# Causal masking for the row maxima of the attention scores: half the units moved from a TensorE mask matmul to a VectorE add-and-max

A Trainium2 kernel in raw Bass, reviewed for correctness before it was run.

## The reference

~~~python
import numpy as np
import jax
import jax.numpy as jnp
def _softmax(x, axis=-1):
    return jax.nn.softmax(x, axis=axis)
def _gelu(x):
    return jax.nn.gelu(x, approximate=True)
def _silu(x):
    return jax.nn.silu(x)
def _sigmoid(x):
    return jax.nn.sigmoid(x)
def _layernorm(x, axis=-1, eps=1e-05):
    m = jnp.mean(x, axis=axis, keepdims=True)
    v = jnp.var(x, axis=axis, keepdims=True)
    return (x - m) / jnp.sqrt(v + eps)
def _scatter_add(tgt, idx, src, axis=0):
    return tgt.at[idx].add(src)
def _segment_sum(src, seg, n):
    return jax.ops.segment_sum(src, seg, n)
kernel_name = 'mk_lm_tower_d1_tok_ids1024_r4_47531c'
def setup_inputs(seed: int=0):
    np.random.seed(seed)
    _w = jnp.asarray
    def _rec_inputs():
        import jax
        import jax.numpy as jnp
        _rk = jax.random.key(seed)
        x = jax.random.randint(jax.random.fold_in(_rk, 1), (32, 128), 0, 12564, jnp.int32)
        return x
    x = _rec_inputs()
    def _L0_tok_setup():
        import jax, jax.numpy as jnp
        import numpy as np
        VOCAB = 50257
        DIM = 256
        PADDING_IDX = 0
        key = jax.random.key(seed)
        k_w, k_ids = jax.random.split(key)
        weight = jax.random.normal(k_w, (VOCAB, DIM), dtype=jnp.float32)
        weight = weight.at[PADDING_IDX].set(0.0)
        input_ids = jax.random.randint(k_ids, (16, 512), 0, VOCAB, dtype=jnp.int64)
        return {'weight': weight, 'input_ids': input_ids}
    _L0_tok_all = _L0_tok_setup()
    _L0_tok_in = {k: v for k, v in _L0_tok_all.items() if k in ('weight',)}
    del _L0_tok_all
    def _L0_attn_setup():
        import jax, jax.numpy as jnp
        import numpy as np
        D_MODEL = 256
        NUM_HEADS = 16
        BATCH = 2
        SEQ = 512
        def _trunc_normal(key, shape, std):
            return jax.random.truncated_normal(key, -3.0, 3.0, shape, dtype=jnp.float32) * std
        key = jax.random.key(seed)
        kx, kq, kk, kv, ko = jax.random.split(key, 5)
        std = (2.0 / (D_MODEL + D_MODEL)) ** 0.5
        return {'X': jax.random.normal(kx, (BATCH, SEQ, D_MODEL), dtype=jnp.float32), 'q_proj': _trunc_normal(kq, (D_MODEL, D_MODEL), std), 'k_proj': _trunc_normal(kk, (D_MODEL, D_MODEL), std), 'v_proj': _trunc_normal(kv, (D_MODEL, D_MODEL), std), 'o_proj': _trunc_normal(ko, (D_MODEL, D_MODEL), std)}
    _L0_attn_all = _L0_attn_setup()
    _L0_attn_in = {k: v for k, v in _L0_attn_all.items() if k in ('q_proj', 'k_proj', 'v_proj', 'o_proj')}
    del _L0_attn_all
    def _L0_ffn_setup():
        import jax, jax.numpy as jnp
        import numpy as np
        CAPACITY_FACTOR = 1.25
        key = jax.random.key(seed)
        k1, k2, k3, k4 = jax.random.split(key, 4)
        B, T, D, F, E = (4, 1024, 256, 1024, 8)
        s = 0.02
        return {'x': jax.random.normal(k1, (B, T, D), dtype=jnp.float32), 'wg': jax.random.normal(k2, (D, E), dtype=jnp.float32) * s, 'W1': jax.random.normal(k3, (E, D, F), dtype=jnp.float32) * s, 'b1': jnp.zeros((E, F), dtype=jnp.float32), 'W2': jax.random.normal(k4, (E, F, D), dtype=jnp.float32) * s, 'b2': jnp.zeros((E, D), dtype=jnp.float32)}
    _L0_ffn_all = _L0_ffn_setup()
    _L0_ffn_in = {k: v for k, v in _L0_ffn_all.items() if k in ('wg', 'W1', 'b1', 'W2', 'b2')}
    del _L0_ffn_all
    return {'x': x, 'L0_tok_weight': _L0_tok_in['weight'], 'L0_attn_q_proj': _L0_attn_in['q_proj'], 'L0_attn_k_proj': _L0_attn_in['k_proj'], 'L0_attn_v_proj': _L0_attn_in['v_proj'], 'L0_attn_o_proj': _L0_attn_in['o_proj'], 'L0_ffn_wg': _L0_ffn_in['wg'], 'L0_ffn_W1': _L0_ffn_in['W1'], 'L0_ffn_b1': _L0_ffn_in['b1'], 'L0_ffn_W2': _L0_ffn_in['W2'], 'L0_ffn_b2': _L0_ffn_in['b2']}
def reference(x, L0_tok_weight, L0_attn_q_proj, L0_attn_k_proj, L0_attn_v_proj, L0_attn_o_proj, L0_ffn_wg, L0_ffn_W1, L0_ffn_b1, L0_ffn_W2, L0_ffn_b2):
    import jax
    import jax.numpy as jnp
    def _L0_tok_ref(weight, input_ids):
        import jax, jax.numpy as jnp
        import numpy as np
        VOCAB = 50257
        DIM = 256
        PADDING_IDX = 0
        return jnp.take(weight, input_ids, axis=0)
    def _L0_attn_ref(X, q_proj, k_proj, v_proj, o_proj):
        import jax, jax.numpy as jnp
        import numpy as np
        D_MODEL = 256
        NUM_HEADS = 16
        BATCH = 2
        SEQ = 512
        def _trunc_normal(key, shape, std):
            return jax.random.truncated_normal(key, -3.0, 3.0, shape, dtype=jnp.float32) * std
        B, S, D = X.shape
        H = NUM_HEADS
        d_k = D // H
        q_w = q_proj.reshape(H, d_k, D)
        k_w = k_proj.reshape(H, d_k, D)
        v_w = v_proj.reshape(H, d_k, D)
        o_w = o_proj.reshape(D, H, d_k).transpose(1, 0, 2)
        q = jnp.einsum('hkd,bsd->bhsk', q_w, X)
        k = jnp.einsum('hkd,bsd->bhsk', k_w, X)
        v = jnp.einsum('hkd,bsd->bhsk', v_w, X)
        scale = 1.0 / jnp.sqrt(jnp.asarray(d_k, dtype=X.dtype))
        scores = jnp.einsum('bhqk,bhsk->bhqs', q, k) * scale
        causal = jnp.tril(jnp.ones((S, S), dtype=bool))
        scores = jnp.where(causal, scores, jnp.asarray(-jnp.inf, dtype=scores.dtype))
        attn = jax.nn.softmax(scores, axis=-1)
        attn_out = jnp.einsum('bhqs,bhsk->bhqk', attn, v)
        return jnp.einsum('hdv,bhsv->bsd', o_w, attn_out)
    def _L0_ffn_ref(x, wg, W1, b1, W2, b2):
        import jax, jax.numpy as jnp
        import numpy as np
        CAPACITY_FACTOR = 1.25
        B, T, D = x.shape
        E = wg.shape[1]
        N = B * T
        capacity = int(N / E * CAPACITY_FACTOR) + 1
        xf = x.reshape(N, D)
        logits = xf @ wg
        scores = jax.nn.softmax(logits, axis=-1)
        top1 = jnp.argmax(scores, axis=-1)
        combine_w = jnp.take_along_axis(scores, top1[:, None], axis=1)[:, 0]
        oh = jax.nn.one_hot(top1, E, dtype=jnp.int32)
        rank = jnp.take_along_axis(jnp.cumsum(oh, axis=0), top1[:, None], axis=1)[:, 0] - 1
        valid = rank < capacity
        trash = E * capacity
        slot = jnp.where(valid, top1 * capacity + rank, trash)
        buf = jnp.zeros((E * capacity + 1, D), dtype=x.dtype).at[slot].set(xf)
        eb = buf[:E * capacity].reshape(E, capacity, D)
        h = jax.nn.gelu(jnp.einsum('ecd,edf->ecf', eb, W1) + b1[:, None, :], approximate=False)
        y = jnp.einsum('ecf,efd->ecd', h, W2) + b2[:, None, :]
        yf = y.reshape(E * capacity, D)
        gathered = yf[jnp.minimum(slot, E * capacity - 1)]
        out_flat = jnp.where(valid[:, None], gathered, 0.0) * combine_w[:, None]
        return out_flat.reshape(B, T, D)
    h = _L0_tok_ref(L0_tok_weight, x)
    h = h + _L0_attn_ref(_layernorm(h, axis=-1), L0_attn_q_proj, L0_attn_k_proj, L0_attn_v_proj, L0_attn_o_proj)
    h = h + _L0_ffn_ref(_layernorm(h, axis=-1), L0_ffn_wg, L0_ffn_W1, L0_ffn_b1, L0_ffn_W2, L0_ffn_b2)
    return h
_drawn_inputs = setup_inputs
def setup_inputs(seed=0):
    import zlib
    import numpy as np
    out = dict(_drawn_inputs(seed))
    spreads = {'L0_ffn_b1': (0.0, 0.8), 'L0_ffn_b2': (0.0, 0.423)}
    factors = {'L0_ffn_W1': 2.767}
    for name, (base, spread) in spreads.items():
        noise = np.random.default_rng([zlib.crc32(name.encode()), seed]).standard_normal(out[name].shape)
        drawn = base * np.exp(spread * noise) if base else spread * noise
        out[name] = jnp.asarray(drawn.astype(out[name].dtype))
    for name, factor in factors.items():
        out[name] = (out[name] * factor).astype(out[name].dtype)
    return out
~~~

## The kernel before

This version passed the check below.

Parts that the change does not touch are left out, as marked.

~~~python
from contextlib import ExitStack
import concourse.bass as bass
from concourse import mybir
P = 128
F32 = mybir.dt.float32
F32R = mybir.dt.float32r
BF16 = mybir.dt.bfloat16
U32 = mybir.dt.uint32
I32 = mybir.dt.int32
ALU = mybir.AluOpType
ACT = mybir.ActivationFunctionType
AX_X = mybir.AxisListType.X
EPS = 1e-5
MASKED = -1e30
RING = 4
UNITS = 8
AHEAD = 6
ROW = 260
class Turn:
    def __init__(self, n, off, period):
        self.n, self.off, self.period = n, off, period
        self.slot = off % period
# ... lines 23 to 30 left out
def wait(engine, semaphore, value):
    if isinstance(value, int) and value <= 0:
        return
    engine.wait_ge(semaphore, value)
def hold(engine, semaphore, value):
    wait(engine, semaphore, value)
    if not isinstance(value, int):
        engine.nop(nofuse=True)
def lm_block(nc, x, table, wq, wk, wv, wo, wg, W1, b1, W2, b2, out):
    NB, S = x.shape
    D = table.shape[1]
    E, _, F = W1.shape
    H, DK = 16, D // 16
    N = NB * S
    CAP = int(N / E * 1.25) + 1
    KC = D // P
    GB = 2
    NG = NB // GB
    GT = GB * S
    QUADS = H // 4
    PARTS = 3
    KS_ROWS = 6 * DK
    SCALE = float(DK) ** -0.5
    NT = 6
    TS = -(-CAP // NT)
    TS += TS % 2
    SL = NT * TS
    NH = SL // 2
    FC = F // P
    NOWHERE = 1 << 20
    assert S == P and TS <= P and NH <= 512
    tab = nc.dram_tensor("token_of_slot", [E * SL, 1], U32)
    rows = nc.dram_tensor("h_rows", [N, ROW], F32)
    qparts = [nc.dram_tensor(f"q_parts{i}", [PARTS, D, GT], BF16) for i in range(RING)]
    kparts = [nc.dram_tensor(f"k_parts{i}", [PARTS, D, GT], BF16) for i in range(RING)]
    outf = out.rearrange("b s d -> (b s) d")
    with ExitStack() as whole:
        def sb_in(scope):
            return lambda name, shape, dt: scope.enter_context(nc.sbuf_tensor(name, shape, dt))
        sb = sb_in(whole)
        def sem(name):
            return whole.enter_context(nc.semaphore(name))
        bank = {n: whole.enter_context(nc.psum_tensor(n, [P, 512], F32))
                for n in ("S0", "S1", "C0", "C1", "PV", "M0", "M1", "M2")}
        bS = [bank["S0"], bank["S1"]]
        bC = [bank["C0"], bank["C1"]]
        bPV, bM0, bM1, bM2 = bank["PV"], bank["M0"], bank["M1"], bank["M2"]
# ... lines 78 to 91 left out
def attention_phase(nc, sb_in, sem, v):
    x, table, wq, wk, wv, wo, wg, b1, b2 = (v[n] for n in ("x", "table", "wq", "wk", "wv", "wo", "wg", "b1", "b2"))
    NB, S, D, E, H, DK, CAP, KC, GB, NG, GT, QUADS = (
        v[n] for n in ("NB", "S", "D", "E", "H", "DK", "CAP", "KC", "GB", "NG", "GT", "QUADS"))
    PARTS, KS_ROWS, SCALE, SL, FC, NOWHERE, N = (
        v[n] for n in ("PARTS", "KS_ROWS", "SCALE", "SL", "FC", "NOWHERE", "N"))
    tab, rows, qparts, kparts, outf, idx, d_idx, NT = (
        v[n] for n in ("tab", "rows", "qparts", "kparts", "outf", "idx", "d_idx", "NT"))
    bS, bC, bPV, bM0, bM1, bM2 = (v[n] for n in ("bS", "bC", "bPV", "bM0", "bM1", "bM2"))
    identf, biases, halfneg, raw, load_experts = (
        v[n] for n in ("identf", "biases", "halfneg", "raw", "load_experts"))
    BIG = float(NOWHERE)
    with ExitStack() as scope:
        sb = sb_in(scope)
        identb = sb("identb", [P, P], BF16)
        maskb = sb("maskb", [P, 4, S], BF16)
        trib = sb("trib", [P, P], BF16)
        onesb = sb("onesb", [P, P], BF16)
# ... lines 110 to 112 left out
        limit = sb("limit", [P, E], F32)
        tid_all = sb("tid_all", [P, NB], U32)
        nowhere = sb("nowhere", [96, E * SL // 96], U32)
        wraw = raw[1][:, 0:4 * KC * D].rearrange("p (m c d) -> p m c d", m=4, c=KC)
        wh = [sb(f"wh{m}", [P, KC, D], F32R) for m in range(4)]
        wl = [sb(f"wl{m}", [P, KC, D], F32R) for m in range(4)]
        wgs = sb("wgs", [P, KC, E], F32)
        bias_raw = sb("bias_raw", [E * (FC + KC), P], F32)
        xi = sb("xi", [NB, S], I32)
        xf = sb("xf", [NB, S], F32)
        idt = sb("idt", [P, NB], U32)
        h = sb("h", [P, NB, ROW], F32)
        st1 = sb("st1", [P, GB, 6], F32)
        mv1 = sb("mv1", [P, GB, 2], F32)
        ve1 = sb("ve1", [P, GB], F32)
        rs1 = sb("rs1", [P, GB], F32)
        xn = sb("xn", [P, GB, D], F32)
        xth = sb("xth", [P, KC, GT], F32R)
        xtl = sb("xtl", [P, KC, GT], F32R)
        qp = sb("qp", [P, PARTS, KC, GT], BF16)
        kp = sb("kp", [P, PARTS, KC, GT], BF16)
        qr = sb("qr", [P, KC, GT], F32)
        kr = sb("kr", [P, KC, GT], F32)
        qs = [sb(f"qs{i}", [KS_ROWS + 1, H, GT], BF16) for i in range(RING)]
        ks = [sb(f"ks{i}", [KS_ROWS + 1, H, GT], BF16) for i in range(RING)]
        va = [sb(f"va{i}", [P, GB, H, 2 * DK], F32) for i in range(RING)]
        mx = [sb(f"mx{i}", [P, H, GB], F32) for i in range(RING)]
        nm = [sb(f"nm{i}", [GB * H, S], BF16) for i in range(RING)]
        pt = [sb(f"pt{i}", [P, 4, S], F32) for i in range(4)]
        osb = [sb(f"os{i}", [P, QUADS, S], F32) for i in range(GB)]
        rec = sb("rec", [P, GB, H], F32)
        on = sb("on", [P, GB, D], F32)
        oth = sb("oth", [P, KC, GT], F32R)
        otl = sb("otl", [P, KC, GT], F32R)
        st2 = sb("st2", [P, GB, 6], F32)
        mv2 = sb("mv2", [P, GB, 2], F32)
        ve2 = sb("ve2", [P, GB], F32)
        xn2 = sb("xn2", [P, GB, D], F32)
        x2t = sb("x2t", [P, KC, GT], F32)
        lmax = sb("lmax", [P, GB], F32)
        leq = sb("leq", [P, GB, E], F32)
        first = sb("first", [P, GB], F32)
        oh = sb("oh", [P, GB, E], BF16)
        dl = sb("dl", [P, GB, E], F32)
        ex = sb("ex", [P, GB, E], F32)
        se = sb("se", [P, GB], F32)
        cn = sb("cn", [P, GB, E], F32)
        over = sb("over", [P, GB, E], F32)
        pl = sb("pl", [P, GB, E], F32)
        pm = sb("pm", [P, GB, E], F32)
        pos = sb("pos", [P, GB], U32)
        tid = sb("tid", [P, GB], U32)
        d_x, d_w, d_c, d_init, d_ones, v_ones = (sem(n) for n in ("d_x", "d_w", "d_c", "d_init", "d_ones", "v_ones"))
        d_g = [sem(f"d_g{i}") for i in range(RING)]
        d_qw, d_kw = sem("d_qw"), sem("d_kw")
        d_q = [sem(f"d_q{i}") for i in range(RING)]
        d_k = [sem(f"d_k{i}") for i in range(RING)]
        d_sh = [sem(f"d_sh{i}") for i in range(RING)]
        d_rows, d_tab = sem("d_rows"), sem("d_tab")
        g_set, g_cst, v_cst = sem("g_set"), sem("g_cst"), sem("v_cst")
        v_xf, pe_id, v_idt, pe_w, a_wh, v_wl = (sem(n) for n in ("v_xf", "pe_id", "v_idt", "pe_w", "a_wh", "v_wl"))
        pe_bias, v_bias = sem("pe_bias"), sem("v_bias")
        pe_T, pe_Q, pe_K, pe_V, pe_S, pe_mT, pe_C, pe_PV, pe_OT, pe_oT, pe_O, pe_x2T, pe_lg, pe_rk = (
            sem("pe_" + n) for n in ("T", "Q", "K", "V", "S", "mT", "C", "PV", "OT", "oT", "O", "x2T", "lg", "rk"))
        a_xth, a_q1, a_q2, a_k1, a_k2, a_V, a_exp, a_nm, a_os, a_oth, a_x2t, a_ex = (
            sem("a_" + n) for n in ("xth", "q1", "q2", "k1", "k2", "V", "exp", "nm", "os", "oth", "x2t", "ex"))
        v_st1, v_mv1, v_ve1, v_xn, v_xtl, v_qr, v_kr, v_mx, v_rec, v_on, v_otl = (
            sem("v_" + n) for n in ("st1", "mv1", "ve1", "xn", "xtl", "qr", "kr", "mx", "rec", "on", "otl"))
        v_h1, v_st2, v_mv2, v_ve2, v_xn2, v_lmax, v_leq, v_first, v_dl, v_se, v_w = (
            sem("v_" + n) for n in ("h1", "st2", "mv2", "ve2", "xn2", "lmax", "leq", "first", "dl", "se", "w"))
        v_oh, v_cn, v_over, v_pl, v_pm, v_base, v_tid, v_pos = (
            sem("v_" + n) for n in ("oh", "cn", "over", "pl", "pm", "base", "tid", "pos"))
        p_q3, p_k3, p_sel, p_rs1, p_rs2 = (sem("p_" + n) for n in ("q3", "k3", "sel", "rs1", "rs2"))
        def group(n, off):
            if isinstance(n, int) and not 0 <= off < NG:
                return None
            return Turn(n, off, RING)
        FIRST = AHEAD + 1
        ROUNDS = (NG - 1 - FIRST) // RING
        AFTER = FIRST + RING * ROUNDS
        LAST = NG + AHEAD
        def steps(eng, step):
            for i in range(FIRST):
                step(0, i)
            with eng.Fori(0, ROUNDS) as n:
                for c in range(RING):
                    step(n, FIRST + c)
            for i in range(AFTER, LAST):
                step(0, i)
        def shift_unit(n, i, s, lag):
            d, u = divmod(s - lag, UNITS)
            return group(n, i + d), u
        S_LAG, C_LAG, PV_LAG = UNITS + 4, 2 * UNITS + 7, 3 * UNITS + 1
        def weight_columns(w, m):
            bank = (bM1, bM2, bS[0], bS[1])[m]
            if m > 1:
                return [(w[:, :, :], bank[:, :].rearrange("p (k d) -> p k d", k=KC))]
            return [(w[:, k, c * P:(c + 1) * P].rearrange("p (d j) -> p d j", d=DK),
                     bank[:, k * D:(k + 1) * D].rearrange("p (j c d) -> p c d j", c=KC, d=DK)[:, c])
                    for k in range(KC) for c in range(KC)]
        block = scope.enter_context(nc.Block())
        @block.sync
        def _(sp):
            sp.dma_start(xi[:, :], x).then_inc(d_x, 16)
            for m, w in enumerate((wq, wk, wv, wo)):
                sp.dma_start(wraw[:, m], w.rearrange("(c p) d -> p c d", p=P)).then_inc(d_w, 16)
            sp.dma_start(wgs[:, :, :], wg.rearrange("(k p) e -> p k e", p=P)).then_inc(d_c, 16)
            sp.dma_start(bias_raw[0:E * FC, :], b1.rearrange("e (c p) -> (e c) p", p=P)).then_inc(d_c, 16)
            sp.dma_start(bias_raw[E * FC:, :], b2.rearrange("e (c p) -> (e c) p", p=P)).then_inc(d_c, 16)
            sp.wait_ge(g_set, 1)
            sp.dma_start(tab[:, :].rearrange("(p n) o -> p (n o)", p=96), nowhere[:, :]).then_inc(d_init, 16)
            sp.wait_ge(v_ones, 1)
            for i in range(RING):
                sp.dma_start(ks[i][KS_ROWS:KS_ROWS + 1, :, :], onesb[0:H * GT // P, :]).then_inc(d_ones, 16)
            load_experts(sp, 0, 0)
            sp.wait_ge(pe_w, 4)
            load_experts(sp, 1, 1)
            def stacks_q(parts, stacked, done):
                at = 0
                for part, times in enumerate((3, 2, 1)):
                    sp.dma_start(stacked[at:at + times * DK, :, :],
                                 parts[part].rearrange("(d h) t -> d h t", d=DK).unsqueeze(0)
                                 .to_broadcast([times, DK, H, GT])).then_inc(done, 16)
                    at += times * DK
# ... lines 237 to 242 left out
            def step(n, i):
                g = group(n, i)
                if g:
                    hold(sp, pe_C, g.back(RING - 1).times(UNITS))
                    hold(sp, p_q3, g.times(1, 1))
                    sp.dma_start(qparts[g.slot][:, :, :].rearrange("a (p k) t -> p a (k t)", p=P),
                                 qp[:, :, :, :].rearrange("p a k t -> p a (k t)")).then_inc(d_qw, 16)
                    hold(sp, p_k3, g.times(1, 1))
                    sp.dma_start(kparts[g.slot][:, :, :].rearrange("a (p k) t -> p a (k t)", p=P),
                                 kp[:, :, :, :].rearrange("p a k t -> p a (k t)")).then_inc(d_kw, 16)
                g2 = group(n, i - 2)
                if g2:
                    hold(sp, a_nm, g2.times(1, 1))
                    hold(sp, pe_C, g2.back(RING - 1).times(UNITS))
                    sp.dma_start(qs[g2.slot][KS_ROWS:KS_ROWS + 1, :, :].rearrange("p h (b t) -> p (h b) t", b=GB),
                                 nm[g2.slot][:, :]).then_inc(d_sh[g2.slot], 16)
                if g:
                    hold(sp, d_qw, g.times(16, 16))
                    stacks_q(qparts[g.slot], qs[g.slot], d_q[g.slot])
                    hold(sp, d_kw, g.times(16, 16))
                    stacks_k(kparts[g.slot], ks[g.slot], d_k[g.slot])
                g = group(n, i - 6)
                if g:
                    hold(sp, v_w, g.times(1, 1))
                    hg = h[:, bass.ds(g.times(GB), GB), :]
                    sp.dma_start(rows[bass.ds(g.times(GT), GT), :].rearrange("(b p) c -> p b c", p=P),
# ... lines 269 to 276 left out
        def _(pool):
            pool.memset(identf[:, :], 0.0).then_inc(g_cst, 1)
            pool.memset(nowhere[:, :], NOWHERE).then_inc(g_set, 1)
            pool.memset(maskb[:, :, :], 0.0).then_inc(g_cst, 1)
            pool.memset(trib[:, :], 1.0).then_inc(g_cst, 1)
            pool.wait_ge(g_cst, 3)
            pool.affine_select(out=identf[:, :], in_=identf[:, :], compare_op=ALU.not_equal, fill=1.0, base=0,
                               pattern=[[-1, P]], channel_multiplier=1).then_inc(g_set, 1)
            pool.affine_select(out=maskb[:, :, :], in_=maskb[:, :, :], compare_op=ALU.is_ge, fill=MASKED, base=0,
                               pattern=[[0, 4], [-1, S]], channel_multiplier=1).then_inc(g_set, 1)
            pool.affine_select(out=trib[:, :], in_=trib[:, :], compare_op=ALU.is_ge, fill=0.0, base=0,
# ... lines 288 to 290 left out
            def store_slots(g, b):
                hold(pool, v_tid, g.times(1, 1))
                hold(pool, v_pos, g.times(1, 1))
                pool.indirect_dma_start(out=tab[:, :],
                                        out_offset=bass.IndirectOffsetOnAxis(ap=pos[:, b:b + 1], axis=0),
                                        in_=tid[:, b:b + 1], in_offset=None,
                                        bounds_check=E * SL - 1, oob_is_err=False).then_inc(d_tab, 16)
            def gather(g):
                wait(pool, d_g[g % RING], 16 * GB * (g // RING))
# ... lines 300 to 346 left out
        def _(act):
# ... lines 348 to 352 left out
            def step(n, i):
                def scores(s):
                    g, u = shift_unit(n, i, s, C_LAG)
                    if g:
                        wait(act, pe_C, g.times(UNITS, u + 1))
                        wait(act, pe_PV, g.times(UNITS, u - 3))
                        act.activation(pt[u % 4][:, :, :], bC[u % 2][:, :].rearrange("p (j t) -> p j t", j=4),
                                       ACT.Exp, scale=SCALE).then_inc(a_exp, 1)
                def values(g, b):
                    if g:
                        wait(act, pe_PV, g.times(UNITS, 4 * b + 4))
                        act.activation(osb[b][:, :, :], bPV[:, :].rearrange("p (a t) -> p a t", a=QUADS),
                                       ACT.Copy).then_inc(a_os, 1)
# ... lines 366 to 370 left out
                def second_part(g, rest_done, parts, rest, second_done):
                    wait(act, rest_done, g.times(1, 1))
                    act.activation(parts[:, 1], rest[:, :, :], ACT.Copy).then_inc(second_done, 1)
                def from_bank(dst, src, done, g, signal):
                    wait(act, done, g.times(1, 1))
                    act.activation(dst[:, :, :], src[:, :].rearrange("p (k t) -> p k t", k=KC), ACT.Copy
# ... lines 377 to 408 left out
                if g0:
                    wait(act, pe_V, g0.times(1, 1))
                    wait(act, pe_PV, g0.back(RING - 1).times(UNITS))
                    act.activation(va[g0.slot][:, :, :, 0:DK].rearrange("p b h d -> p (b h) d"),
                                   bM1[:, :].rearrange("p (c d) -> p c d", d=DK), ACT.Copy).then_inc(a_V, 1)
            steps(act, step)
        @block.tensor
        def _(pe):
# ... lines 417 to 420 left out
            for m in range(4):
                dst = [bM1, bM2, bS[0], bS[1]][m]
                for k in range(KC):
                    for c in range(KC):
                        last = pe.transpose(dst[:, k * D + c * P:k * D + (c + 1) * P],
                                            wraw[:, m, c, k * P:(k + 1) * P], identf[:, :])
                last.then_inc(pe_w, 1)
# ... lines 428 to 437 left out
            pe.wait_ge(g_set, 6)
            def passes(dst, lhs, rhs, last_of=None):
                pairs = [(a, b) for k in range(KC) for a, b in ((0, 0), (0, 1), (1, 0))]
                for m, (a, b) in enumerate(pairs):
                    k = m // 3
                    last = pe.matmul(dst, lhs[a](k), rhs[b](k), start=(m == 0), stop=(m == len(pairs) - 1))
                return last
            def turn4(dst, src):
                for k in range(KC):
                    for b in range(GB):
                        at = (k * GB + b) * P
                        last = pe.transpose(dst[:, at:at + P], src[:, b, k * P:(k + 1) * P], identf[:, :])
                return last
            def project(dst, m):
                for c in range(KC):
                    last = passes(dst[:, c * GT:(c + 1) * GT],
                                  [lambda k, w=w, c=c: w[m][:, k, c * P:(c + 1) * P] for w in (wh, wl)],
                                  [lambda k, t=t: t[:, k, :] for t in (xth, xtl)])
                return last
            def turn_values(dst, g, b):
                wait(pe, a_os, g.times(GB, b + 1))
                for a in range(QUADS):
                    last = pe.transpose(dst[:, a * P:(a + 1) * P], osb[b][:, a, :], identf[:, :])
                last.then_inc(pe_OT, 1)
            pe.wait_ge(v_xn, 1)
            turn4(bM0, xn).then_inc(pe_T, 1)
            def step(n, i):
                for s in range(UNITS):
                    g, u = shift_unit(n, i, s, S_LAG)
                    if g:
                        if u == 0:
                            wait(pe, d_q[g.slot], g.round(48, 48))
                            wait(pe, d_k[g.slot], g.round(48, 48))
                        dst, b = bS[u % 2], u // QUADS
                        wait(pe, v_mx, g.times(UNITS, u - 1))
                        pe.matmul(dst[:, :], identb[:, :], maskb[:, :, :], start=True, stop=False)
                        for j in range(4):
                            hh = (u % QUADS) * 4 + j
                            last = pe.matmul(dst[:, j * S:(j + 1) * S],
                                             qs[g.slot][0:KS_ROWS, hh, b * S:(b + 1) * S],
                                             ks[g.slot][0:KS_ROWS, hh, b * S:(b + 1) * S],
                                             start=False, stop=(j == 3))
                        last.then_inc(pe_S, 1)
                    g, u = shift_unit(n, i, s, C_LAG)
                    if g:
                        if u == 0:
                            wait(pe, d_sh[g.slot], g.round(16, 16))
                        b = u // QUADS
                        wait(pe, a_exp, g.times(UNITS, u - 1))
                        for j in range(4):
                            hh = (u % QUADS) * 4 + j
                            last = pe.matmul(bC[u % 2][:, j * S:(j + 1) * S],
                                             ks[g.slot][:, hh, b * S:(b + 1) * S],
                                             qs[g.slot][:, hh, b * S:(b + 1) * S], start=True, stop=True)
                        last.then_inc(pe_C, 1)
                    g = group(n, i - 4)
                    if g and s == 2:
                        wait(pe, v_h1, g.times(1))
                        wait(pe, a_V, g.times(1, 4) if group(n, i - 1) else NG)
                        turn_values(bM1, g, 1)
                    if g and s == 3:
                        wait(pe, v_on, g.times(GB, GB))
                        turn4(bM1, on).then_inc(pe_oT, 1)
                    g = group(n, i)
                    if g and s == 2:
                        wait(pe, a_nm, g.back(3).times(1, 1))
                        wait(pe, v_base, g.back(6).times(1, 2))
                        project(bM2, 1).then_inc(pe_K, 1)
                    if g and s == 7:
                        wait(pe, v_h1, g.back(4).times(1, 1))
                        wait(pe, a_V, g.times(1))
                        for b in range(GB):
# ... lines 510 to 520 left out
                    if g and s == 4:
                        wait(pe, v_mx, g.times(UNITS, UNITS))
                        wait(pe, a_k1, g.times(1, 3) if group(n, i) else NG)
                        wait(pe, v_kr, g.times(1, 3) if group(n, i) else NG)
                        wait(pe, v_base, g.back(4).times(1, 2))
                        pe.transpose(bM2[0:GB * H, 0:S], mx[g.slot][:, :, :].rearrange("p h b -> p (h b)"), identf[:, :]).then_inc(pe_mT, 1)
                    g = group(n, i - 4)
                    if g and s == 5:
# ... lines 529 to 549 left out
                    if g and s == 1:
                        wait(pe, v_oh, g.times(1, 1))
                        wait(pe, v_dl, g.times(1, 1))
                        pe.matmul(bM2[:, 0:E], trib[:, :], oh[:, 0, :], start=True, stop=True)
                        pe.matmul(bM2[:, E:2 * E], trib[:, :], oh[:, 1, :], start=True, stop=False)
                        pe.matmul(bM2[:, E:2 * E], onesb[:, :], oh[:, 0, :], start=False, stop=True)
                        pe.matmul(bM2[:, 2 * E:3 * E], onesb[:, :], oh[:, 0, :], start=True, stop=False)
                        pe.matmul(bM2[:, 2 * E:3 * E], onesb[:, :], oh[:, 1, :], start=False, stop=True
                                  ).then_inc(pe_rk, 1)
                    g = group(n, i)
# ... lines 560 to 570 left out
                    if g:
                        b = u // QUADS
                        if u == 0:
                            wait(pe, a_V, g.times(1, 1))
                        if u % QUADS == 0:
                            wait(pe, a_os, g.times(GB, b))
                        wait(pe, p_sel, g.times(UNITS, u + 1))
                        for j in range(4):
                            hh = (u % QUADS) * 4 + j
                            last = pe.matmul(bPV[32 * j:32 * j + 32, (u % QUADS) * S:(u % QUADS + 1) * S],
                                             va[g.slot][:, b, hh, :], pt[u % 4][:, j, :], start=True, stop=True)
                        last.then_inc(pe_PV, 1)
            steps(pe, step)
        @block.vector
        def _(dve):
# ... lines 586 to 590 left out
            dve.wait_ge(g_set, 2)
            dve.tensor_copy(identb[:, :], identf[:, :]).then_inc(v_cst, 1)
            dve.wait_ge(pe_id, 1)
            dve.tensor_copy(idt[:, :], bM0[:, 0:NB]).then_inc(v_idt, 1)
# ... lines 595 to 598 left out
            dve.tensor_scalar(iota8[:, :, :], eps_of[:, :].rearrange("p (b e) -> p b e", b=GB), -float(E), None,
                              ALU.add).then_inc(v_cst, 1)
            dve.tensor_scalar(base[:, :], eps_of[:, 0:E], float(SL), -1.0, ALU.mult, ALU.add).then_inc(v_base, 1)
            dve.tensor_scalar(limit[:, :], eps_of[:, 0:E], float(SL), float(CAP - 1), ALU.mult, ALU.add
                              ).then_inc(v_cst, 1)
            for m in range(4):
                dve.wait_ge(a_wh, m + 1)
                for (dst, src), (high, _) in zip(weight_columns(wl[m], m), weight_columns(wh[m], m)):
                    last = dve.tensor_tensor(dst, src, high.bitcast(F32), ALU.subtract)
                last.then_inc(v_wl, 1)
            dve.wait_ge(pe_bias, 1)
            dve.tensor_copy(biases[:, :], bC[0][:, 0:E * (FC + KC)]).then_inc(v_bias, 1)
            dve.wait_ge(v_cst, 6)
            def stats(g, st, mv, ve, s_st, s_mv, s_ve):
                for b in range(GB):
                    last = dve.bn_stats(st[:, b, :], h[:, bass.ds(g.times(GB, b), 1), 0:D].rearrange("p a d -> p (a d)"))
                last.then_inc(s_st, 1)
                hold(dve, s_st, g.times(1, 1))
                for b in range(GB):
                    last = dve.bn_aggr(mv[:, b, :], st[:, b, :])
                last.then_inc(s_mv, 1)
                wait(dve, s_mv, g.times(1, 1))
                dve.tensor_scalar(ve[:, :], mv[:, :, 1], EPS, None, ALU.add).then_inc(s_ve, 1)
            def normalise(g, dst, mv, rs, done):
                for b in range(GB):
                    last = dve.tensor_scalar(dst[:, b, :],
                                             h[:, bass.ds(g.times(GB, b), 1), 0:D].rearrange("p a d -> p (a d)"),
                                             mv[:, b, 0:1], rs(b), ALU.subtract, ALU.mult)
                last.then_inc(done, 1)
            def stats1(g):
                wait(dve, d_g[g.slot], g.round(16 * GB, 16 * GB))
                hold(dve, v_xn, g.times(1))
                stats(g, st1, mv1, ve1, v_st1, v_mv1, v_ve1)
            def norm1(g):
                wait(dve, p_rs1, g.times(1, 1))
                normalise(g, xn, mv1, lambda b: rs1[:, b:b + 1], v_xn)
            g0 = group(0, 0)
            stats1(g0)
            norm1(g0)
            def step(n, i):
                def maxima(s):
                    g, u = shift_unit(n, i, s, S_LAG)
                    if g:
                        wait(dve, pe_S, g.times(UNITS, u + 1))
                        dve.tensor_reduce(mx[g.slot][:, 4 * (u % QUADS):4 * (u % QUADS) + 4, u // QUADS],
                                          bS[u % 2][:, :].rearrange("p (j t) -> p j t", j=4), AX_X, ALU.max
                                          ).then_inc(v_mx, 1)
                def low_part(g, dst, src, high, high_done, signal):
                    wait(dve, high_done, g.times(1, 1))
                    dve.tensor_tensor(dst[:, :, :], src[:, :].rearrange("p (k t) -> p k t", k=KC),
                                      high[:, :, :].bitcast(F32), ALU.subtract).then_inc(signal, 1)
                def rest_of(g, src, parts, rest, first_done, third_done, rest_done):
                    wait(dve, first_done, g.times(1, 1))
                    wait(dve, third_done, g.times(1))
                    dve.tensor_tensor(rest[:, :, :], src[:, :].rearrange("p (k t) -> p k t", k=KC), parts[:, 0],
                                      ALU.subtract).then_inc(rest_done, 1)
                def divide(g, b, bank):
                    src = bank[:, :].rearrange("p (h c) -> p h c", h=H)
                    wait(dve, pe_OT, g.times(GB, b + 1))
                    dve.reciprocal(rec[:, b, :], src[:, :, DK]).then_inc(v_rec, 1)
                    wait(dve, v_rec, g.times(GB, b + 1))
                    dve.tensor_tensor(on[:, b, :].rearrange("p (h d) -> p h d", h=H), src[:, :, 0:DK],
                                      rec[:, b, :].unsqueeze(2).to_broadcast([P, H, DK]), ALU.mult
                                      ).then_inc(v_on, 1)
                g0, g3, g4, g5, g6, nxt = (group(n, i - k) for k in (0, 3, 4, 5, 6, -1))
                if g0:
                    low_part(g0, xtl, bM0, xth, a_xth, v_xtl)
                maxima(0)
                if g6:
                    weigh(g6)
                maxima(1)
                if g6:
                    place(g6)
                if g0:
# ... lines 673 to 689 left out
                if g4:
                    wait(dve, pe_O, g4.times(1, 1))
                    hg = h[:, bass.ds(g4.times(GB), GB), 0:D]
                    dve.tensor_tensor(hg, bM1[:, :].rearrange("p (b d) -> p b d", b=GB), hg, ALU.add
                                      ).then_inc(v_h1, 1)
                if nxt:
# ... lines 696 to 699 left out
                if g4:
                    wait(dve, v_h1, g4.times(1, 1))
                    hold(dve, v_xn2, g4.times(1))
                    stats(g4, st2, mv2, ve2, v_st2, v_mv2, v_ve2)
                maxima(7)
                if g5:
                    route(g5)
            def spread(t):
                return t[:, :].unsqueeze(2).to_broadcast([P, GB, E])
            def route(g):
                lg = bM2[:, 0:GB * E].rearrange("p (b e) -> p b e", b=GB)
                wait(dve, pe_lg, g.times(1, 1))
                dve.tensor_reduce(lmax[:, :], lg, AX_X, ALU.max).then_inc(v_lmax, 1)
                wait(dve, v_lmax, g.times(1, 1))
                dve.tensor_tensor(leq[:, :, :], lg, spread(lmax), ALU.is_equal).then_inc(v_leq, 1)
# ... lines 715 to 721 left out
            def weigh(g):
                wait(dve, a_ex, g.times(1, 1))
                dve.tensor_reduce(se[:, :], ex[:, :, :], AX_X, ALU.add).then_inc(v_se, 1)
                wait(dve, v_se, g.times(1, 1))
                dve.reciprocal(h[:, bass.ds(g.times(GB), GB), D], se[:, :]).then_inc(v_w, 1)
            def place(g):
                wait(dve, pe_rk, g.times(1, 1))
                wait(dve, v_base, g.times(1, 1))
                rk = bM2[:, 0:GB * E].rearrange("p (b e) -> p b e", b=GB)
                dve.tensor_tensor(cn[:, :, :], rk, base[:, :].unsqueeze(1).to_broadcast([P, GB, E]), ALU.add
                                  ).then_inc(v_cn, 1)
                wait(dve, v_cn, g.times(1, 1))
                dve.tensor_tensor(base[:, :], bM2[:, GB * E:(GB + 1) * E], base[:, :], ALU.add).then_inc(v_base, 1)
                dve.tensor_tensor(over[:, :, :], cn[:, :, :], limit[:, :].unsqueeze(1).to_broadcast([P, GB, E]),
                                  ALU.is_gt).then_inc(v_over, 1)
                wait(dve, v_over, g.times(1, 1))
                dve.scalar_tensor_tensor(out=pl[:, :, :], in0=over[:, :, :], scalar=BIG, in1=cn[:, :, :],
                                         op0=ALU.mult, op1=ALU.add).then_inc(v_pl, 1)
                wait(dve, v_pl, g.times(1, 1))
                dve.tensor_tensor(pm[:, :, :], pl[:, :, :], oh[:, :, :], ALU.mult).then_inc(v_pm, 1)
# ... lines 742 to 744 left out
                with nc.allow_low_precision(reason="slot numbers are whole and far below 2**24"):
                    dve.tensor_reduce(pos[:, :], pm[:, :, :], AX_X, ALU.add).then_inc(v_pos, 1)
            steps(dve, step)
def expert_phase(nc, sb_in, sem, v):
    D, E, KC, F, FC, SL, NT, TS, NH, N = (v[n] for n in ("D", "E", "KC", "F", "FC", "SL", "NT", "TS", "NH", "N"))
# ... lines 750 to 756 left out
    NU = 2 * FC
    DOWN = 2 * KC
    TURNS = NT // 2
    PIECES = 8
    PC = 2 * KC * F // PIECES
    assert KC * F == FC * D and TURNS % 2 == 1
    with ExitStack() as scope:
# ... lines 764 to 811 left out
        def _(pool):
# ... lines 813 to 826 left out
            def fetch(e, j):
                pool.indirect_dma_start(out=xs[e.slot][:, j, :], out_offset=None, in_=rows[:, :],
                                        in_offset=bass.IndirectOffsetOnAxis(ap=idx_in[:, j:j + 1], axis=0),
                                        bounds_check=N - 1, oob_is_err=False).then_inc(d_xs[e.slot][j], 16)
            pool.wait_ge(d_idx, 16)
            pool.wait_ge(v_xs0, 1)
# ... lines 833 to 839 left out
            def step(n, i):
# ... lines 841 to 844 left out
                for j in range(NT):
                    hold(pool, v_ys, e.times(NT, j + 1))
                    pool.indirect_dma_start(out=outf,
                                            out_offset=bass.IndirectOffsetOnAxis(ap=idx_out[:, j:j + 1], axis=0),
                                            in_=ys[j][:, :], in_offset=None,
                                            bounds_check=N - 1, oob_is_err=False).then_inc(d_out[j], 16)
                    if e2:
                        fetch(e2, j)
# ... lines 853 to 965 left out
        def _(dve):
# ... lines 967 to 1001 left out
            def finish(e, j):
                wait(dve, e_back, e.times(NT, j + 1))
                wait(dve, d_out[j], e.times(16))
                dve.scalar_tensor_tensor(out=ys[j][:, :], in0=back_bank[j % 2][0:TS, 0:D],
                                         scalar=xs[e.slot][:, j, D:D + 1], in1=xs[e.slot][:, j, 0:D],
                                         op0=ALU.mult, op1=ALU.add).then_inc(v_ys, 1)
            def step(n, i):
                e, e0, e1 = expert(n, i), expert(n, i - 1), expert(n, i + 1)
# ... lines 1010 to 1032 left out
_INS = ["x", "L0_tok_weight", "L0_attn_q_proj", "L0_attn_k_proj", "L0_attn_v_proj", "L0_attn_o_proj",
        "L0_ffn_wg", "L0_ffn_W1", "L0_ffn_b1", "L0_ffn_W2", "L0_ffn_b2"]
def kernel(**inputs):
# ... lines 1036 to 1041 left out
    for name in _INS:
        a = _np.ascontiguousarray(inputs[name])
        arrays[f"in_{name}_dram"] = a
        args.append(nc.dram_tensor(f"in_{name}_dram", a.shape, _mybir.dt.from_np(a.dtype), kind="ExternalInput").ap())
    nb, s = inputs["x"].shape
    d = inputs["L0_tok_weight"].shape[1]
    args.append(nc.dram_tensor("out_0_dram", (nb, s, d), _mybir.dt.float32, kind="ExternalOutput").ap())
# ... lines 1049 to 1052 left out
~~~

## The change

The score pass adds a causal mask in PSUM with an identity matmul before each unit's four score matmuls, only so that VectorE can take the row maxima. The change takes that matmul off TensorE for every even unit. There VectorE adds `maskb` and reduces with max in one fused instruction per head, writing the sums to a scratch tile and the maximum straight into `mx`. Odd units keep the old path, so the work is shared between the two engines.

~~~diff
--- before.py
+++ after.py
@@ -139,8 +139,9 @@
         mx = [sb(f"mx{i}", [P, H, GB], F32) for i in range(RING)]
         nm = [sb(f"nm{i}", [GB * H, S], BF16) for i in range(RING)]
         pt = [sb(f"pt{i}", [P, 4, S], F32) for i in range(4)]
         osb = [sb(f"os{i}", [P, QUADS, S], F32) for i in range(GB)]
+        masked = sb("masked", [P, S], BF16)
         rec = sb("rec", [P, GB, H], F32)
         on = sb("on", [P, GB, D], F32)
         oth = sb("oth", [P, KC, GT], F32R)
         otl = sb("otl", [P, KC, GT], F32R)
@@ -202,8 +203,10 @@
         def shift_unit(n, i, s, lag):
             d, u = divmod(s - lag, UNITS)
             return group(n, i + d), u
         S_LAG, C_LAG, PV_LAG = UNITS + 4, 2 * UNITS + 7, 3 * UNITS + 1
+        def masked_by_dve(u):
+            return u % 2 == 0
         def weight_columns(w, m):
             bank = (bM1, bM2, bS[0], bS[1])[m]
             if m > 1:
                 return [(w[:, :, :], bank[:, :].rearrange("p (k d) -> p k d", k=KC))]
@@ -469,15 +472,16 @@
                             wait(pe, d_q[g.slot], g.round(48, 48))
                             wait(pe, d_k[g.slot], g.round(48, 48))
                         dst, b = bS[u % 2], u // QUADS
                         wait(pe, v_mx, g.times(UNITS, u - 1))
-                        pe.matmul(dst[:, :], identb[:, :], maskb[:, :, :], start=True, stop=False)
+                        if not masked_by_dve(u):
+                            pe.matmul(dst[:, :], identb[:, :], maskb[:, :, :], start=True, stop=False)
                         for j in range(4):
                             hh = (u % QUADS) * 4 + j
                             last = pe.matmul(dst[:, j * S:(j + 1) * S],
                                              qs[g.slot][0:KS_ROWS, hh, b * S:(b + 1) * S],
                                              ks[g.slot][0:KS_ROWS, hh, b * S:(b + 1) * S],
-                                             start=False, stop=(j == 3))
+                                             start=masked_by_dve(u), stop=masked_by_dve(u) or j == 3)
                         last.then_inc(pe_S, 1)
                     g, u = shift_unit(n, i, s, C_LAG)
                     if g:
                         if u == 0:
@@ -638,8 +642,17 @@
             def step(n, i):
                 def maxima(s):
                     g, u = shift_unit(n, i, s, S_LAG)
                     if g:
+                        if masked_by_dve(u):
+                            hold(dve, pe_S, g.times(UNITS, u + 1))
+                            for j in range(4):
+                                head = (u % QUADS) * 4 + j
+                                last = dve.tensor_tensor_reduce(
+                                    masked[:, :], bS[u % 2][:, j * S:(j + 1) * S], maskb[:, 0, :], 1.0, -3e38,
+                                    ALU.add, ALU.max, mx[g.slot][:, head, u // QUADS:u // QUADS + 1])
+                            last.then_inc(v_mx, 1)
+                            return
                         wait(dve, pe_S, g.times(UNITS, u + 1))
                         dve.tensor_reduce(mx[g.slot][:, 4 * (u % QUADS):4 * (u % QUADS) + 4, u // QUADS],
                                           bS[u % 2][:, :].rearrange("p (j t) -> p j t", j=4), AX_X, ALU.max
                                           ).then_inc(v_mx, 1)
~~~

## The check

The check is the build for the chip, then a run in the instruction-level simulator with its race detector on. The run must end, and the outputs must be finite and agree with the reference within bounds. The ways it can end:

A. it passes
B. a data race: two accesses to the same memory (SBUF, PSUM or DRAM) that nothing orders, a PSUM bank conflict among them
C. a semaphore race: a wait that different increments can meet, or an increment or clear that is not ordered with a wait and can change what the wait sees
D. deadlock or hang: instructions wait on each other for ever, whether the build finds the cycle, the simulator stops, or the run times out
E. NaN or inf turns up in an output or on the way
F. wrong values: finite, but they differ from the reference by more than the check allows
G. a read of memory that was never written or still holds another tile's data, or an access out of bounds
H. the build refuses the kernel: no space, an operand or instruction that the hardware rules do not allow, or a check of the builder such as low-precision accumulation
I. the chip stops the program with an error

## The review, before the run

**PSUM banks and accumulation flags.** `dst` is `bS[u % 2]`, so even units always use `bS[0]` and odd units always use `bS[1]`. Within the score loop the two schemes therefore never share a bank.

On `bS[0]` each of the four matmuls now has `start=True, stop=True` on its own 128 columns. Each start clears the written-bits of the whole bank but not the data (Trainium skill, "PSUM — Partial Sum Buffer"). Nothing accumulates afterwards, so this is harmless. The `bC` matmuls already use the same pattern. All 512 columns are written before `pe_S` rises. On `bS[1]` the mask matmul still opens the group and the four score matmuls add to it.

**PE against DVE on `bS[0]`.** Before unit u, PE waits `v_mx >= 8g + u - 1`, which means units up to u-2 are finished. The DVE branch increments `v_mx` once, on the last of its four instructions, and DVE completes in order. The existing `bn_stats` loop relies on the same rule. Each unit still gives one increment, so a group still gives 8, and the wait before the `mx` transpose, `g.times(UNITS, UNITS)`, still fits. The DVE side waits for `pe_S` at `8g + u + 1`, as before.

**`maskb` read by DVE.** DVE's own visible wait is only `g_set` 2, while the `maskb` select is the third increment. The order comes through PE: it executes `pe.wait_ge(g_set, 6)` before any score matmul, and DVE waits for `pe_S` from those matmuls. `maskb` is only read after that.

**`mx`.** The destination `mx[g.slot][:, head, b:b+1]` has `head = (u % QUADS) * 4 + j`. These are the same 16×2 cells that the old strided reduce filled, each written once per group. The slot comes round four groups later, after PE's transpose of the old contents. The `pe_S` wait covers that transpose through PE's order.

**`masked`.** This place deserves the least trust. The four instructions of a unit all write the same `[P, S]` scratch with no wait between them. Nothing reads it. Between units, the chain `v_mx` to PE to `pe_S` orders the writes. Inside a unit only DVE program order does.

The skill page "VectorE: DVE Perf Modes" describes a same-engine read after write as unsafe. Here there are only writes after writes, in an engine that takes its queue in order. PE already writes one region repeatedly without waits in this kernel. A detector that demands a semaphore for every same-engine overlap would still report it.

**Instruction rules.** One tensor input comes from PSUM and one from SBUF, so neither the two-PSUM-input rule nor the quadrant rule applies. Mixed fp32 and bf16 inputs already occur in `rest_of`. The accumulator output is fp32, while the bf16 result is a scratch value. The doubts are the positional order `1.0, -3e38, ALU.add, ALU.max` and a builder check on the bf16 output. `hold` puts a register-valued wait on a nop, as the kernel already does before `bn_aggr`.

**Space.** The scratch costs 256 bytes per partition. The visible attention tiles come to about 177 KB. If the two `raw` buffers take 16 KiB each, the total is near 211,000 of about 212,800 usable bytes, so it still fits. The size of `raw` is not shown.

**Numerics.** `maskb` is 0 for s ≤ q and -1e30 above, the same plane that the identity matmul added. Every row has an unmasked element, so the seed -3e38 never wins. Only the maximum leaves this path. It becomes the bf16 shift `nm`, which cancels between numerator and denominator, so rounding in the scratch cannot matter. The exponentials come from `bC`, which did not change.

**Deadlock.** No new cross-engine edge is added, and all waits keep their values. The early `return` leaves `maxima` only, so the rest of the step is issued.

Chances: A 0.62, B 0.19, C 0.01, D 0.02, E 0.01, F 0.03, G 0.01, H 0.10, I 0.01.

Forecast: A

## The result

The version failed with a data race.

~~~text
RaceCondition: Single-core race (core 0)
WRITE(masked) without proper synchronization with prior op WRITE(masked) which is DVE instruction #45, but this WRITE is only synchronized with DVE instructions through #43.
Prior Instruction I-4940 : DVE TENSOR_TENSOR_REDUCE_ADD_MAX wait:S[pe_S]>=1 out=[dt.bfloat16@masked_set:[[128, 128], [1, 128]], dt.float32@mx0_set:[[32, 128], [1, 1]]] in=[dt.float32@S0_set:[[512, 128], [1, 128]], dt.bfloat16@maskb_set:[[512, 128], [1, 128]], -300000000000000000000000000000000000000, 1] isa_opcode=174 verify=True op_name=TENSOR_TENSOR_REDUCE_ADD_MAX rd1_en=True subdim=0 shape=CustomDveShape.TTSS imm2=0.0 row=1 perf_max=0 stateful=False 
Current Instruction I-4941 : DVE TENSOR_TENSOR_REDUCE_ADD_MAX out=[dt.bfloat16@masked_set:[[128, 128], [1, 128]], dt.float32@mx0_set+2:[[32, 128], [1, 1]]] in=[dt.float32@S0_set+128:[[512, 128], [1, 128]], dt.bfloat16@maskb_set:[[512, 128], [1, 128]], -300000000000000000000000000000000000000, 1] isa_opcode=174 verify=True op_name=TENSOR_TENSOR_REDUCE_ADD_MAX rd1_en=True subdim=0 shape=CustomDveShape.TTSS imm2=0.0 row=1 perf_max=0 stateful=False 
~~~

## The repair

A later version passed the same check. Against the failing version:

~~~diff
--- before.py
+++ after.py
@@ -134,19 +134,19 @@
         qr = sb("qr", [P, KC, GT], F32)
         kr = sb("kr", [P, KC, GT], F32)
         qs = [sb(f"qs{i}", [KS_ROWS + 1, H, GT], BF16) for i in range(RING)]
         ks = [sb(f"ks{i}", [KS_ROWS + 1, H, GT], BF16) for i in range(RING)]
         va = [sb(f"va{i}", [P, GB, H, 2 * DK], F32) for i in range(RING)]
         mx = [sb(f"mx{i}", [P, H, GB], F32) for i in range(RING)]
         nm = [sb(f"nm{i}", [GB * H, S], BF16) for i in range(RING)]
         pt = [sb(f"pt{i}", [P, 4, S], F32) for i in range(4)]
         osb = [sb(f"os{i}", [P, QUADS, S], F32) for i in range(GB)]
-        masked = sb("masked", [P, S], BF16)
+        masked = sb("masked", [P, 4, S], BF16)
         rec = sb("rec", [P, GB, H], F32)
         on = sb("on", [P, GB, D], F32)
         oth = sb("oth", [P, KC, GT], F32R)
         otl = sb("otl", [P, KC, GT], F32R)
         st2 = sb("st2", [P, GB, 6], F32)
         mv2 = sb("mv2", [P, GB, 2], F32)
         ve2 = sb("ve2", [P, GB], F32)
         xn2 = sb("xn2", [P, GB, D], F32)
         x2t = sb("x2t", [P, KC, GT], F32)
@@ -199,19 +199,19 @@
                 for c in range(RING):
                     step(n, FIRST + c)
             for i in range(AFTER, LAST):
                 step(0, i)
         def shift_unit(n, i, s, lag):
             d, u = divmod(s - lag, UNITS)
             return group(n, i + d), u
         S_LAG, C_LAG, PV_LAG = UNITS + 4, 2 * UNITS + 7, 3 * UNITS + 1
         def masked_by_dve(u):
-            return u % 2 == 0
+            return u in (1, 6)
         def weight_columns(w, m):
             bank = (bM1, bM2, bS[0], bS[1])[m]
             if m > 1:
                 return [(w[:, :, :], bank[:, :].rearrange("p (k d) -> p k d", k=KC))]
             return [(w[:, k, c * P:(c + 1) * P].rearrange("p (d j) -> p d j", d=DK),
                      bank[:, k * D:(k + 1) * D].rearrange("p (j c d) -> p c d j", c=KC, d=DK)[:, c])
                     for k in range(KC) for c in range(KC)]
         block = scope.enter_context(nc.Block())
         @block.sync
@@ -642,19 +642,19 @@
             def step(n, i):
                 def maxima(s):
                     g, u = shift_unit(n, i, s, S_LAG)
                     if g:
                         if masked_by_dve(u):
                             hold(dve, pe_S, g.times(UNITS, u + 1))
                             for j in range(4):
                                 head = (u % QUADS) * 4 + j
                                 last = dve.tensor_tensor_reduce(
-                                    masked[:, :], bS[u % 2][:, j * S:(j + 1) * S], maskb[:, 0, :], 1.0, -3e38,
+                                    masked[:, j, :], bS[u % 2][:, j * S:(j + 1) * S], maskb[:, 0, :], 1.0, -3e38,
                                     ALU.add, ALU.max, mx[g.slot][:, head, u // QUADS:u // QUADS + 1])
                             last.then_inc(v_mx, 1)
                             return
                         wait(dve, pe_S, g.times(UNITS, u + 1))
                         dve.tensor_reduce(mx[g.slot][:, 4 * (u % QUADS):4 * (u % QUADS) + 4, u // QUADS],
                                           bS[u % 2][:, :].rearrange("p (j t) -> p j t", j=4), AX_X, ALU.max
                                           ).then_inc(v_mx, 1)
                 def low_part(g, dst, src, high, high_done, signal):
                     wait(dve, high_done, g.times(1, 1))
~~~

## Which parts matter

Each of these was run through the same check:

- only the part of the repair at lines 143 to 143 (from `masked = sb("masked", [P, S], BF16)`) of the failing version: was refused by the build ("AssertionError: custom_op TENSOR_TENSOR_REDUCE_ADD_MAX: free size mismatch: AP[0] has 128 elements per partition, AP[1] has 512 elements per partition /   line 760, in _: steps(dve, step) /   line 197, in steps: step(0, i)")
- only the part of the repair at lines 208 to 208 (from `return u % 2 == 0`) of the failing version: failed with a data race, as before
- only the part of the repair at lines 651 to 651 (from `masked[:, :], bS[u % 2][:, j * S:(j + 1) * S], maskb[:, 0, :], 1.0, -3`) of the failing version: was refused by the build ("IndexError: too many indices for AP: access pattern is 2-dimensional, but 3 were indexed /   line 760, in _: steps(dve, step) /   line 197, in steps: step(0, i)")
- the repair without its part at lines 143 to 143 (from `masked = sb("masked", [P, S], BF16)`) of the failing version: was refused by the build ("IndexError: too many indices for AP: access pattern is 2-dimensional, but 3 were indexed /   line 760, in _: steps(dve, step) /   line 197, in steps: step(0, i)")
- the repair without its part at lines 208 to 208 (from `return u % 2 == 0`) of the failing version: passed the check
- the repair without its part at lines 651 to 651 (from `masked[:, :], bS[u % 2][:, j * S:(j + 1) * S], maskb[:, 0, :], 1.0, -3`) of the failing version: was refused by the build ("AssertionError: custom_op TENSOR_TENSOR_REDUCE_ADD_MAX: free size mismatch: AP[0] has 128 elements per partition, AP[1] has 512 elements per partition /   line 760, in _: steps(dve, step) /   line 197, in steps: step(0, i)")

## Why

The fault is that four VectorE instructions of one unit write the same scratch bytes with nothing between them. The failing version declares `masked = sb("masked", [P, S], BF16)`. The loop `for j in range(4):` issues `dve.tensor_tensor_reduce(` with `masked[:, :]` as its output on every trip. The only increment is `last.then_inc(v_mx, 1)` after the loop, and no wait stands inside it.

The two instructions in the message can be counted out. I-4940 waits for `pe_S` at 1. `g.times(UNITS, u + 1)` equals 1 only for group 0, unit 0. It reads `S0` at offset 0 and writes `mx0` at offset 0, so it is j = 0.

I-4941 reads `S0` at +128, which is `j * S` for j = 1. It writes `mx0` at +2, which is head 1 in a tensor whose last dimension is `GB = 2`. It carries no wait.

Both list the output `masked_set:[[128, 128], [1, 128]]`, so the overlap is complete. I-4940 is DVE instruction #45. At I-4941 the checker knows VectorE as complete only through #43. It does not accept VectorE's program order as ordering these two overlapping writes.

The `mx` outputs are not at fault, because each head has its own cell. The score reads are covered by the `pe_S` wait of j = 0.

The repair has three parts. The cure is the pair `masked = sb("masked", [P, 4, S], BF16)` and `masked[:, j, :]`. Each j now has its own 128-column plane, so no two instructions of a unit overlap.

Reuse of a plane in a later unit was already ordered. PE executes `wait(pe, v_mx, g.times(UNITS, u - 1))` before a unit's scores, and VectorE waits for the `pe_S` that those scores raise. With even units, unit 2 of group g needs `v_mx` at 8g + 1, which covers unit 0. Unit 0 of the next group needs 8(g + 1) - 1 = 8g + 7, which covers unit 6.

The change of `masked_by_dve` from `return u % 2 == 0` to `return u in (1, 6)` has nothing to do with the fault. Alone it "failed with a data race, as before", and the repair without it passed.

The two `masked` lines cannot be tested one at a time. The wider tile alone is refused with "free size mismatch", because `masked[:, :]` then has 512 elements per partition against 128. The new index alone is refused with "too many indices for AP". Those refusals are shape errors and say nothing about the race. That the pair is enough follows from the run without the `u in (1, 6)` line.

The pair removes the overlap itself, so it is a cure and not a way of hiding it from the checker. Incrementing a semaphore on each j and waiting for it before the next would also order the writes to the old tile (not run).

The printed message does not show whether later pairs of j or later units would have been reported too, since it names only one pair.

## On a chip

No harm to results is visible: the change adds `masked`, nothing reads it, and the `mx` cells that carry the maxima are disjoint, so whichever write lands last leaves the output the same. This rests on the code. The skill page "VectorE: DVE Perf Modes" reports stale same-engine reads after writes and no measurement of two overlapping writes, so the chip's order for them is not shown.

## The review in hindsight

The review named the cause and chose another letter. It said of `masked` "This place deserves the least trust", saw that inside a unit "only DVE program order" orders the writes, and wrote that a strict detector "would still report it". It still gave B only 0.19.

The step that went wrong is "Here there are only writes after writes, in an engine that takes its queue in order", supported by "PE already writes one region repeatedly without waits in this kernel". That assumed the checker accepts program order on VectorE. PE accumulating into PSUM is a different engine and memory, and shows nothing about two VectorE writes to SBUF.

The kernel's own VectorE code pointed the other way. `stats1` has `hold(dve, v_xn, g.times(1))`, a wait by VectorE on a semaphore that its own `normalise` raises. The visible use of that wait is to keep the rewrite of `mv1` behind VectorE's own earlier reads of it. The nearby loops without waits write disjoint slices: `st[:, b, :]`, `mv[:, b, :]`, `dst[:, b, :]`. The new loop is the only one shown on VectorE that rewrites the same bytes unguarded.

The reading of the reuse between units was right, and the passing run with even units bears it out.

## What to carry to other kernels

In hand-synchronised code under a race detector, treat two overlapping VectorE writes as needing an order beyond program order, even when the tile is scratch that nothing reads. When a fused instruction must have a full-size output that is thrown away, look at every repeat of it in a loop: give each repeat its own slice, or order the repeats. Then check separately that the semaphore chain orders reuse in the next round. When program order is the only argument left, see whether the kernel waits on its own engine in similar places.
